# Graph transformer attention layer with layer norm, skip weights and feed-forward tail

A Trainium2 kernel in Tile, and a series of changes to it. Each change is traced through the code, then its result is given.

The kernel first folds weights head by head: the SP queue loads 256-row pairs, ScalarE with VectorE or GpSimd splits them into high and low parts, TensorE accumulates products in PSUM banks, and `evac` stores them as scaled float16 pairs. Generators advanced between those matmuls normalise `x` into `table` and plan edge groups. A loop over `NQ` = 44 group quartets then gathers node rows, transposes them, and runs `scores`, `softmax`, `zsum` and `ztrans`, with `u_work` and the tails interleaved; a fallback branch covers graphs that the plan does not fit. Every PSUM tag has one slot, so a new tile of a tag waits until each access to the earlier tile is done, and Tile derives all semaphores from the traced accesses.

## The inputs

The reference program's inputs, by name, type and shape:

~~~text
x: float32 [1250, 512]
src: int32 [20000]
dst: int32 [20000]
L0_gnn_Wq: float32 [512, 2048]
L0_gnn_bq: float32 [2048]
L0_gnn_Wk: float32 [512, 2048]
L0_gnn_bk: float32 [2048]
L0_gnn_Wv: float32 [512, 2048]
L0_gnn_bv: float32 [2048]
L0_gnn_Wskip: float32 [512, 2048]
L0_gnn_bskip: float32 [2048]
L0_gnn_Wlin: float32 [2048, 512]
L0_gnn_blin: float32 [512]
L0_gnn_gamma: float32 [512]
L0_gnn_beta: float32 [512]
L0_ffn_and_w1: float32 [160, 160]
L0_ffn_and_b1: float32 [160]
L0_ffn_and_w2: float32 [160, 160]
L0_ffn_and_b2: float32 [160]
L0_ffn_or_w1: float32 [160, 160]
L0_ffn_or_b1: float32 [160]
L0_ffn_or_w2: float32 [160, 160]
L0_ffn_or_b2: float32 [160]
L0_ffn_xor_w1: float32 [160, 160]
L0_ffn_xor_b1: float32 [160]
L0_ffn_xor_w2: float32 [160, 160]
L0_ffn_xor_b2: float32 [160]
~~~

## The kernel

This version passes the check below. Parts that the changes do not touch are left out, as marked.

~~~python
from contextlib import ExitStack
import concourse.bass as bass
import concourse.tile as tile
from concourse import mybir
from concourse._compat import with_exitstack
F = mybir.dt.float32
R = mybir.dt.float32r
H = mybir.dt.float16
B = mybir.dt.bfloat16
I = mybir.dt.int32
AF = mybir.ActivationFunctionType
OP = mybir.AluOpType
AX = mybir.AxisListType
N, D, NH, HC, E = 1250, 512, 4, 2048, 20000
KC = D // 128
TN = 125
NT = N // TN
GD = 8
EW = 128
NB = E // EW
NC, CN, CG = 4, 313, 44
NG = NC * CG
NQ = NG // 4
NS = NG * GD
NU = NS // 128
PAIRS = [(0,)] + [(t, t + 1) for t in range(1, NU, 2)]
EPS = 1e-5
BIG = 1e30
ROUND = float(1.5 * 2 ** 23)
def rows(ap, offset, pattern):
    return bass.AP(tensor=ap.tensor, offset=ap.offset + offset, ap=pattern)
@with_exitstack
def graph_ffn(ctx, tc, x, src, dst, WqT, WkT, WvT, WskT, Wlin, bias4, blin,
# ... lines 34 to 36 left out
    const = ctx.enter_context(tc.tile_pool(name="const", bufs=1))
    dram = ctx.enter_context(tc.tile_pool(name="dram", bufs=1, space=bass.MemoryType.DRAM))
    PS = bass.MemoryType.PSUM
    def copy_act(o, i, **k):
        act.activation(o, i, AF.Identity, **k)
    def mm3(o, lh, ll, rh, rl, first, last):
        pe.matmul(o, lh, rh, start=first, stop=False)
        pe.matmul(o, lh, rl, start=False, stop=False)
        pe.matmul(o, ll, rh, start=False, stop=last)
    table = dram.tile([N, 2 * D], H, name="table")
    dstp = dram.tile([NB + 2, EW], I, name="dstp")
    srcp = dram.tile([NB + 2, EW], I, name="srcp")
    pd = dram.tile([10, 128], F, name="pd")
    bnd = dram.tile([2, 256], F, name="bnd")
    reld = dram.tile([2, 128, EW], H, name="reld")
    idxT = const.tile([128, 256], I, name="idxT")
    jp = idxT[:, :128]
    pool.iota(jp, pattern=[[1, 128]], base=0, channel_multiplier=-1)
    identf = const.tile([128, 128], F, name="identf")
    dve.tensor_scalar(identf, jp, 0.0, None, op0=OP.is_equal)
    identh = const.tile([128, 128], H, name="identh")
    dve.tensor_scalar(identh, jp, 0.0, None, op0=OP.is_equal)
    pid = const.tile([128, 1], I, name="pid")
    pool.iota(pid, pattern=[[1, 1]], base=0, channel_multiplier=1)
    t8 = const.tile([128, 2], I, name="t8")
    dve.tensor_scalar(t8[:, 0:1], pid, 2, 7, op0=OP.logical_shift_right, op1=OP.bitwise_and)
    dve.tensor_scalar(t8[:, 1:2], pid, 3, None, op0=OP.bitwise_and)
    drow = const.tile([128, 1], F, name="drow")
    dve.tensor_copy(drow, t8[:, 0:1])
    hcol = const.tile([128, 1], F, name="hcol")
    dve.tensor_copy(hcol, t8[:, 1:2])
    h4 = const.tile([128, NH], F, name="h4")
    pool.iota(h4, pattern=[[1, NH]], base=0, channel_multiplier=0, allow_small_or_imprecise_dtypes=True)
    hmask = const.tile([128, NH], F, name="hmask")
    dve.tensor_scalar(hmask, h4, hcol, None, op0=OP.is_equal)
    s32 = const.tile([128, 4], I, name="s32")
    dve.tensor_scalar(s32[:, 0:1], pid, 31, None, op0=OP.bitwise_and)
    dve.tensor_scalar(s32[:, 1:2], pid, 5, None, op0=OP.logical_shift_right)
    s32f = const.tile([128, 2], F, name="s32f")
    dve.tensor_copy(s32f, s32[:, :2])
    selq = const.tile([128, 128], F, name="selq")
    pool.iota(selq, pattern=[[1, 32], [0, NH]], base=0, channel_multiplier=0, allow_small_or_imprecise_dtypes=True)
    dve.tensor_scalar(selq, selq, s32f[:, 0:1], None, op0=OP.is_equal)
    blk = const.tile([128, 4], F, name="blk")
    dve.tensor_scalar(blk, h4, s32f[:, 1:2], None, op0=OP.is_equal)
    zer = const.tile([128, 16], F, name="zer")
    dve.memset(zer, 0.0)
    g8 = const.tile([128, 2], F, name="g8")
    pool.iota(g8, pattern=[[128 * GD, 2]], base=0, channel_multiplier=GD, allow_small_or_imprecise_dtypes=True)
    d8 = const.tile([128, GD], F, name="d8")
    pool.iota(d8, pattern=[[1, GD]], base=0, channel_multiplier=0, allow_small_or_imprecise_dtypes=True)
    nthr = const.tile([128, 10], F, name="nthr")
    pool.iota(nthr, pattern=[[128, 10]], base=0, channel_multiplier=1, allow_small_or_imprecise_dtypes=True)
    w16 = const.tile([128, 4, 16], F, name="w16")
    pool.iota(w16, pattern=[[0, 4], [1, 16]], base=-16, channel_multiplier=0, allow_small_or_imprecise_dtypes=True)
    i16 = const.tile([128, 16], F, name="i16")
    pool.iota(i16, pattern=[[1, 16]], base=0, channel_multiplier=0, allow_small_or_imprecise_dtypes=True)
    gam = const.tile([128, D], F, name="gam")
    bet = const.tile([128, D], F, name="bet")
    w2b = const.tile([128, 480], F, name="w2b")
    b2b = const.tile([128, 2, 3], F, name="b2b")
    w18 = const.tile([18, 480], R, name="w18")
    bvW = const.tile([128, D], F, name="bvW")
    c0b = const.tile([128, D], F, name="c0b")
    slot = const.tile([128, 3, 16], F, name="slot")
    sloti = const.tile([128, 2, 16], I, name="sloti")
    seen = const.tile([1, 1], I, name="seen")
    sbT = const.tile([128, 4, NU], F, name="sbT")
    nrm = const.tile([128, NH, 2, 3], F, name="nrm")
    nrv = const.tile([128, 3, NH, 2], F, name="nrv")
    scA = const.tile([128, 2, NH], F, name="scA")
    scM = const.tile([128, 2, NH + 1], F, name="scM")
    scB = const.tile([128, 4, NH], F, name="scB")
    scR = const.tile([128, 3], F, name="scR")
    scO = const.tile([128, 2], F, name="scO")
    scZ = const.tile([128, NH], F, name="scZ")
    ubs = const.tile([128, KC, NH], F, name="ubs")
    bqk = const.tile([128, NH], F, name="bqk")
    XN = {c: const.tile([128, 2 * KC, 256], H, name=f"xn{c}") for c in range(2)}
    XV = {}
    m16 = ctx.enter_context(tc.tile_pool(name="m16", bufs=1, side="right"))
    mhi = m16.tile([128, KC, NH + 1, D], H, name="mhi")
    mlo = m16.tile([128, KC, NH + 1, D], H, name="mlo")
    a16p = ctx.enter_context(ExitStack())
    a16 = a16p.enter_context(tc.tile_pool(name="a16", bufs=1, side="right"))
    ahi = a16.tile([128, KC, NH, D], H, name="ahi")
    alo = a16.tile([128, KC, NH, D], H, name="alo")
    wb16 = a16.tile([128, KC, 2, NH], H, name="wb16")
    psp = ctx.enter_context(ExitStack())
    ps = psp.enter_context(tc.tile_pool(name="ps", bufs=1, space=PS))
    stg = ctx.enter_context(ExitStack())
    st = stg.enter_context(tc.tile_pool(name="st", bufs=4, side="left"))
    s1p = stg.enter_context(ExitStack())
    s1 = s1p.enter_context(tc.tile_pool(name="s1", bufs=1, side="left"))
    ones = st.tile([128, 128], F, name="ones", bufs=1)
    dve.memset(ones, 1.0)
    def bank(k, shape, dt=F):
        return ps.tile(shape, dt, name=f"b{k}" if k < 7 else "misc")
    squares = []
    def load_pair(w, r0, side, sq, bias=(), diag=None):
        raw = st.tile([128, 2, D], F, name="raw", bufs=3)
        sp.dma_start(raw, w[r0:r0 + 256, :].rearrange("(t p) d -> p t d", p=128))
        if diag is not None:
            for t in range(2):
                v = raw[:, t, (diag + t) * 128:(diag + t + 1) * 128]
                dve.tensor_add(v, v, identf)
        hi = st.tile([128, 2, D], R, name=side + "hi")
        lo = st.tile([128, 2, D], R, name=side + "lo")
        copy_act(hi, raw)
        (pool if w in (WskT,Wlin) else dve).tensor_sub(lo, raw, hi.bitcast(F))
        squares.append((raw, sq))
        for b in bias:
            bias_sum(b[0], raw, *b[1:])
        return hi, lo
    def square():
        while squares:
            raw, sq = squares.pop(0)
            jk = st.tile([128, 2 * D], B, name="jk", bufs=1)
            act.activation(jk, raw.rearrange("p t d -> p (t d)"), AF.Square, accum_out=sq)
    bqs = st.tile([128, NH, KC, 16], R, name="bqs", bufs=1)
    bks = st.tile([128, NH, KC, 16], R, name="bks", bufs=1)
    blr = st.tile([1, D], F, name="blr", bufs=1)
    pool.dma_start(blr, blin)
    brow = s1.tile([64, 128], F, name="pk")
    pool.dma_start(brow, bias4)
    last = s1.tile([1, NB], I, name="last")
    pool.dma_start(last, rows(dst, EW - 1, [[E, 1], [EW, NB]]))
    NPAD = (NB + 2) * EW - E
    pool.dma_start(dstp.rearrange("(o a) b -> o (a b)", o=1)[:, :E], dst.rearrange("(o a) -> o a", o=1))
    pool.dma_start(srcp.rearrange("(o a) b -> o (a b)", o=1)[:, :E], src.rearrange("(o a) -> o a", o=1))
    padi = s1.tile([1, 2, 2 * EW], I, name="cur")
    pool.memset(padi[:, 0], 2000)
    pool.memset(padi[:, 1], 0)
    for k, e in enumerate((dstp, srcp)):
        pool.dma_start(e.rearrange("(o a) b -> o (a b)", o=1)[:, E:], padi[:, k, :NPAD])
    pcol = bank(7, [128, 64])
    pe.transpose(pcol, brow, identf[:64, :64])
    colf = s1.tile([128, 4, NH, KC], F, name="colf")
    dve.tensor_copy(colf.rearrange("p a b c -> p (a b c)"), pcol)
    zb = s1.tile([128, NH * KC * 16], F, name="oth")
    dve.memset(zb, 0.0)
    for v, tl in ((0, bqs), (1, bks)):
        dve.tensor_copy(tl.rearrange("p a b c -> p (a b c)"), zb)
        for h in range(NH):
            r = 8 * v + 2 * h
            dve.tensor_copy(tl[:, h, :, r], colf[:, v, h, :])
            dve.tensor_sub(tl[:, h, :, r + 1], colf[:, v, h, :], tl.bitcast(F)[:, h, :, r])
    def bias_sum(acc, raw, v, h, c):
        for t in range(2):
            b = colf[:, v, h, c + t:c + t + 1]
            if h == c == t == 0:
                dve.tensor_scalar(acc, raw[:, t], b, None, op0=OP.mult)
            else:
                dve.scalar_tensor_tensor(acc, raw[:, t], b, acc, op0=OP.mult, op1=OP.add)
    bsq = s1.tile([128, 3, NH, KC], F, name="bsq")
    dve.tensor_mul(bsq[:, :2], colf[:, :2], colf[:, :2])
    dve.tensor_scalar(bsq[:, 0], bsq[:, 0], 1.0 / D, None, op0=OP.mult)
    dve.tensor_scalar(bsq[:, 1], bsq[:, 1], 1.0 / 64, None, op0=OP.mult)
    dve.tensor_reduce(nrm[:, :, :, 2].rearrange("p h k -> p k h"), bsq[:, :2], axis=AX.X, op=OP.add)
    dve.tensor_mul(bsq[:, 2], colf[:, 0], colf[:, 1])
    bqc = s1.tile([128, NH], F, name="bqc")
    dve.tensor_reduce(bqc, bsq[:, 2], axis=AX.X, op=OP.add)
    def bound(dst, k, a, b):
        t = s1.tile([128, 4], F, name="bnd", bufs=2)
        ti = t.bitcast(I)
        dve.tensor_mul(t[:, 0:1], a, b)
        dve.tensor_scalar(t[:, 0:1], t[:, 0:1], 1e-30, 1e30, op0=OP.max, op1=OP.min)
        dve.tensor_scalar(ti[:, 1:2], ti[:, 0:1], 23, None, op0=OP.logical_shift_right)
        dve.tensor_scalar(ti[:, 1:2], ti[:, 1:2], 129.0, None, op0=OP.add)
        di = dst.bitcast(I)
        dve.tensor_scalar(di[:, 1, k:k + 1], ti[:, 1:2], 1, 23, op0=OP.logical_shift_right,
                          op1=OP.logical_shift_left)
        dve.tensor_scalar(di[:, 0, k:k + 1], di[:, 1, k:k + 1], -1.0, float((254 + 15) << 23), op0=OP.mult,
                          op1=OP.add)
    def sums(src_, n, k=7):
        p = bank(k, [128, n])
        pe.matmul(p, ones, src_, start=True, stop=True)
        return p
    def newton(v, y, a):
        dve.tensor_scalar(y.bitcast(I), v.bitcast(I), 1, None, op0=OP.logical_shift_right)
        dve.tensor_scalar(y.bitcast(I), y.bitcast(I), -1.0, float(0x5F3759DF), op0=OP.mult, op1=OP.add)
        c = 1.0
        for _ in range(3):
            if v.shape[-1] == 1:
                dve.scalar_tensor_tensor(a, y, v, y, op0=OP.mult, op1=OP.mult)
            else:
                dve.tensor_mul(a, y, y)
                dve.tensor_mul(a, a, v)
            dve.scalar_tensor_tensor(y, a, 3.0 * c * c, y, op0=OP.subtract, op1=OP.mult)
            c *= -2.0 * c * c
        return 1.0 / c
    def norm_in():
        XS = {}
        def load(b):
            if b < NT // 2:
                XS[b] = s1.tile([TN, 2, D], F, name="xs", bufs=2)
                pool.dma_start(XS[b], x[2 * b * TN:2 * (b + 1) * TN, :].rearrange("(t p) d -> p t d", p=TN))
# ... lines 234 to 236 left out
        for b in range(NT // 2):
            mv = s1.tile([TN, 2, 2], F, name="mv", bufs=2)
            nr = s1.tile([TN, 3, 2], F, name="nr", bufs=2)
            xs = XS.pop(b)
            for k in range(2):
                bs = s1.tile([TN, 6], F, name="bs", bufs=2)
# ... lines 243 to 250 left out
            pk = s1.tile([TN, 2, 2, D], H, name="pk")
# ... lines 252 to 258 left out
    def plan():
        g16 = s1.tile([128, 128], F, name="g16")
        pool.iota(g16, pattern=[[1, 16], [0, GD]], base=0, channel_multiplier=0, allow_small_or_imprecise_dtypes=True)
        gq = s1.tile([128, 3], I, name="gq")
# ... lines 263 to 265 left out
        gf = s1.tile([128, 3], F, name="gf")
        dve.tensor_copy(gf, gq)
        dve.tensor_scalar(g16, g16, gf[:, 0:1], None, op0=OP.is_equal)
        gm = s1.tile([128, 8], F, name="gm")
        dve.tensor_scalar(gm, d8, gf[:, 1:2], None, op0=OP.is_equal)
        ck = s1.tile([NC * GD, 8], F, name="ck")
        cki = s1.tile([NC * GD, 2], I, name="cki")
# ... lines 273 to 279 left out
        cn = s1.tile([NC, 1], F, name="cn")
        dve.tensor_scalar(cn, pid[:NC, :], float(CN), None, op0=OP.mult)
        dm = s1.tile([128, GD], F, name="dm")
        dve.tensor_scalar(dm, d8, gf[:, 2:3], None, op0=OP.is_equal)
        lastf = s1.tile([1, NB], F, name="junk")
# ... lines 285 to 287 left out
        lb = s1.tile([128, NB], H, name="lb")
        copy_act(lb, pb)
        junk = s1.tile([128, NB], F, name="junk")
        yield
        def count(o, e, thr):
            w = e.shape[-1]
            dve.scalar_tensor_tensor(junk[:, :w], e, thr, one_w[:, :w], op0=OP.is_lt, op1=OP.mult, accum_out=o)
        one_w = s1.tile([128, NB], B, name="one_w")
        dve.memset(one_w, 1.0)
        pc = s1.tile([128, 2, 10], F, name="pc")
# ... lines 298 to 301 left out
        pi = s1.tile([128, 10], I, name="pi")
        dve.tensor_copy(pi, pc[:, 0])
        pw = s1.tile([128, 10, EW], I, name="wi")
# ... lines 305 to 316 left out
        pn = s1.tile([NC * GD, 5, w], F, name="wi")
# ... lines 318 to 332 left out
        cu = s1.tile([NC, CG + 1], F, name="cu")
# ... lines 334 to 340 left out
        bn = s1.tile([NC, 2, CG], F, name="bn")
# ... lines 342 to 345 left out
        bc = s1.tile([128, 2, 2], F, name="bc")
# ... lines 347 to 349 left out
        bi = s1.tile([128, 2], I, name="bi")
        dve.tensor_copy(bi, bc[:, 0, :])
        wp = s1.tile([128, 2], F, name="wp")
# ... lines 353 to 357 left out
        ci = s1.tile([128, 2], I, name="ci")
        dve.tensor_copy(ci, wp)
        wi = s1.tile([128, 2, 2, EW], I, name="wi")
# ... lines 361 to 366 left out
        rel = s1.tile([128, 2, EW], H, name="rel")
# ... lines 368 to 370 left out
        ge = s1.tile([128, 2, EW], H, name="ge")
        dve.tensor_scalar(ge, rel, 0.0, None, op0=OP.is_ge)
        cs = s1.tile([128, 2], F, name="cs")
# ... lines 374 to 377 left out
        fl = s1.tile([128, 1], F, name="fl")
# ... lines 379 to 386 left out
        v8 = s1.tile([128, GD], F, name="v8", bufs=2)
        sl = s1.tile([128, 2, 2, GD], F, name="sl")
# ... lines 389 to 396 left out
        def to_slots(v, n, k0):
            mv = s1.tile([128, 2, n, 8, GD], F, name=f"mv{n}")
            for g in range(2):
                dve.tensor_tensor(mv[:, g], v[:, g, :, None, :].to_broadcast([128, n, 8, GD]),
                                  gm[:, None, :, None].to_broadcast([128, n, 8, GD]), op=OP.mult)
            p = bank(6, [128, 2, n, 8, GD])
            for g in range(2):
                pe.matmul(p[:, g].rearrange("p k t d -> p (k t d)"), g16, mv[:, g].rearrange("p k t d -> p (k t d)"),
                          start=True, stop=True)
            for g in range(2):
                dve.tensor_tensor(mv[:, g], p[:, g], dm[:, None, None, :].to_broadcast([128, n, 8, GD]), op=OP.mult)
                dve.tensor_reduce(slot[:, k0:k0 + n, 8 * g:8 * g + 8], mv[:, g], axis=AX.X, op=OP.add)
# ... lines 409 to 411 left out
        srch = s1.tile([128, 2, EW], H, name="srch")
# ... lines 413 to 418 left out
        ct = s1.tile([128, 2, 1, GD], F, name="ct")
# ... lines 420 to 427 left out
    def ffn_weights():
        w1r = s1.tile([18, 480], F, name="pk")
# ... lines 430 to 440 left out
        hi = s1.tile([18, 480], R, name="xs", bufs=2)
        dve.tensor_copy(hi, w1r)
        lo = s1.tile([18, 480], F, name="xs", bufs=2)
        dve.tensor_sub(lo, w1r, hi.bitcast(F))
        pm = s1.tile([18, 3], F, name="pm")
# ... lines 446 to 454 left out
    def scales_a(pub):
        rw = st.tile([16, D], F, name="raw", bufs=3)
# ... lines 457 to 460 left out
        b = s1.tile([128, 2, KC, NH], F, name="bcol")
# ... lines 462 to 466 left out
        def each(k):
            return scB[:, None, k].to_broadcast([128, KC, NH])
# ... lines 469 to 472 left out
        t = s1.tile([128, NH], F, name="hm")
# ... lines 474 to 478 left out
    def chain(*gs):
        for g in gs:
            yield from g
    plan_work = chain(plan())
    norm_work = chain(norm_in(), ffn_weights())
    def advance(g, n=1):
        for _ in range(n):
            next(g, None)
    def evac(hi, lo, p, s):
        copy_act(hi, p, scale=s)
        dve.scalar_tensor_tensor(lo, p, s, hi, op0=OP.mult, op1=OP.subtract)
    LP, MV, MW, MS = {}, {}, {}, {}
    def load_a(u):
        h, c2 = divmod(u, 2)
        r0 = h * D + c2 * 256
        LP[u] = (load_pair(WqT, r0, "L", nrm[:, h, 0, c2:c2 + 1]), load_pair(WkT, r0, "R", nrm[:, h, 1, c2:c2 + 1]))
    def load_first():
        raw = [st.tile([128, 2, D], F, name="raw", bufs=3) for _ in range(2)]
        pr = [[st.tile([128, 2, D], R, name=side + k) for k in ("hi", "lo")] for side in "LR"]
        for t in range(2):
            for r, (hi, lo), w in zip(raw, pr, (WqT, WkT)):
                sp.dma_start(r[:, t], w[128 * t:128 * t + 128, :])
                copy_act(hi[:, t], r[:, t])
                dve.tensor_sub(lo[:, t], r[:, t], hi[:, t].bitcast(F))
        for k in range(2):
            squares.append((raw[k], nrm[:, 0, k, 0:1]))
        LP[0] = pr
    def load_v(h, c2):
        r0 = h * D + c2 * 256
        MV[h, c2] = load_pair(WvT, r0, "L", nrv[:, 0, h, c2:c2 + 1])
        MW[h, c2] = load_pair(Wlin, r0, "R", nrv[:, 1, h, c2:c2 + 1],
                              [(bvW, 2, h, 2 * c2), (c0b, 3, h, 2 * c2)], 2 * c2 if h == 0 else None)
    def load_s(h, c2):
        MS[h, c2] = load_pair(WskT, h * D + c2 * 256, "L", nrv[:, 2, h, c2:c2 + 1])
    load_first()
    load_a(1)
    square()
    pub = bank(5, [16, D])
    nb = 0
    for h in range(NH):
        pa = [bank((nb + i) % 5, [128, D]) for i in range(KC)]
        nb += KC
        for c2 in range(2):
            u = 2 * h + c2
            if u + 2 < 2 * NH:
                load_a(u + 2)
            else:
                load_v(0, u + 2 - 2 * NH)
            if u >= 2 * NH - 2:
                square()
            (qh, ql), (kh, kl) = LP.pop(u)
            for c in range(2):
                cc = 2 * c2 + c
                f, e = (h == 0 and cc == 0), (h == NH - 1 and cc == KC - 1)
                if cc == KC - 1:
                  with tc.high_priority(offset=150):
                    p = sums(nrm[:, h].rearrange("p a b -> p (a b)"), 6)
                    n2 = s1.tile([128, 2], F, name="n2", bufs=2)
                    dve.tensor_reduce(n2, p.rearrange("p (a b) -> p a b", b=3), axis=AX.X, op=OP.add)
                    bound(scA, h, n2[:, 0:1], n2[:, 1:2])
                for i in range(KC):
                    s = slice(i * 128, (i + 1) * 128)
                    mm3(pa[i], qh[:, c, s], ql[:, c, s], kh[:, c], kl[:, c], cc == 0, cc == KC - 1)
                pe.matmul(pub, bqs[:, h, cc, :], kh[:, c], start=f, stop=False)
                pe.matmul(pub, bqs[:, h, cc, :], kl[:, c], start=False, stop=False)
                pe.matmul(pub, bks[:, h, cc, :], qh[:, c], start=False, stop=False)
                pe.matmul(pub, bks[:, h, cc, :], ql[:, c], start=False, stop=e)
                if cc == KC - 1:
                  with tc.high_priority(offset=150):
                    for i in range(KC):
                        evac(ahi[:, i, h, :], alo[:, i, h, :], pa[i], scA[:, 0, h:h + 1])
                if c == 1:
                    square()
                advance(norm_work)
                advance(plan_work, 4)
    advance(norm_work)
    scales_a(pub)
    psk = [bank(2 + i, [128, D]) for i in range(KC)]
    nb = 0
    for h in range(NH):
        pairs = [MV.pop((h, k)) for k in range(2)], [MW.pop((h, k)) for k in range(2)]
        V = [(a[:, c], b[:, c]) for a, b in pairs[0] for c in range(2)]
        W = [(a[:, c], b[:, c]) for a, b in pairs[1] for c in range(2)]
        for i in range(KC):
# ... lines 563 to 567 left out
            if i == 0:
              with tc.high_priority(offset=150):
                pn = bank(nb % 2, [128, 2, 2])
                nb += 1
                for k in range(2):
                    pe.matmul(pn[:, k], ones, nrv[:, k, h, :], start=True, stop=True)
                n2 = s1.tile([128, 2], F, name="n2", bufs=2)
                dve.tensor_reduce(n2, pn, axis=AX.X, op=OP.add)
                bound(scM, h, n2[:, 0:1], n2[:, 1:2])
            p = bank(nb % 2, [128, D])
            nb += 1
            for c in range(KC):
                mm3(p, V[c][0][:, s], V[c][1][:, s], W[c][0], W[c][1], c == 0, c == KC - 1)
            with tc.high_priority(offset=150):
                evac(mhi[:, i, h, :], mlo[:, i, h, :], p, scM[:, 0, h:h + 1])
            advance(norm_work)
            advance(plan_work, 4)
        for c2 in range(2):
            if h + 1 < NH:
# ... lines 587 to 589 left out
            for c in range(2):
                cc = 2 * c2 + c
                f, e = (h == 0 and cc == 0), (h == NH - 1 and cc == KC - 1)
                for i in range(KC):
                    s = slice(i * 128, (i + 1) * 128)
                    mm3(psk[i], sh[:, c, s], sl[:, c, s], W[cc][0], W[cc][1], f, e)
                advance(plan_work, 4)
    advance(norm_work, 1000)
    advance(plan_work, 1000)
    pn = bank(nb % 2, [128, 2, 2 * NH])
    nb += 1
    for k in range(2):
        pe.matmul(pn[:, k], ones, nrv[:, 1 + k].rearrange("p h b -> p (h b)"), start=True, stop=True)
    n2 = s1.tile([128, 2], F, name="n2", bufs=2)
    dve.tensor_reduce(n2, pn, axis=AX.X, op=OP.add)
    bound(scM, NH, n2[:, 0:1], n2[:, 1:2])
    bm = s1.tile([128, 4], F, name="bm")
    dve.tensor_reduce(bm[:, 0:1], scM[:, 1], axis=AX.X, op=OP.max)
    dve.tensor_reduce(bm[:, 1:2], scM[:, 0], axis=AX.X, op=OP.min)
    dve.tensor_copy(scO[:, 0:1], bm[:, 1:2])
    dve.tensor_scalar(scO[:, 1:2], bm[:, 0:1], 2.0 ** -23, None, op0=OP.mult)
    zz = s1.tile([128, NH], F, name="hm")
    dve.tensor_scalar(zz, scM[:, 0, :NH], bm[:, 0:1], 2.0 ** -3, op0=OP.mult, op1=OP.mult)
    dve.tensor_mul(zz, zz, hmask)
    dve.tensor_reduce(scR[:, 2:3], zz, axis=AX.X, op=OP.add)
    dve.tensor_scalar(scZ, scM[:, 1, :NH], bm[:, 1:2], 2.0 ** -27, op0=OP.mult, op1=OP.mult)
    dve.tensor_scalar(gam, gam, -1.0 / 8192, None, op0=OP.mult)
    s1p.close()
    def load_xn(T, xg):
        pool.indirect_dma_start(out=xg, out_offset=None, in_=table,
                                in_offset=bass.IndirectOffsetOnAxis(ap=sloti[:, 0, T:T + 1], axis=0))
        sp.dma_start_transpose(XV[T], xg)
    def views(c):
        for k, T in enumerate(PAIRS[c]):
            XV[T] = XN[c][:, :, 128 * k:128 * k + 128]
    for c in range(2):
        xg = st.tile([128, 2, 2 * D], H, name="raw", bufs=3)
# ... lines 627 to 638 left out
    gs = gp.enter_context(tc.tile_pool(name="gs", bufs=2, side="left"))
    UT, X, XT, SP_, MK, PP, RDN, PT, ZS, ZT, FP = ({} for _ in range(11))
    def qbk(nt, xv):
        p = bank(7, [128, 2, 8])
        for k in range(nt):
            n = slice(128 * k, 128 * k + 128)
            for i in range(KC):
                pe.matmul(p[:, k, :NH], xv[:, KC + i, n], wb16[:, i, 0, :], start=(i == 0), stop=False,
                          skip_group_check=True)
            for i in range(KC):
                pe.matmul(p[:, k, :], xv[:, i, n], wb16[:, i].rearrange("p a b -> p (a b)"),
                          start=False, stop=(i == KC - 1), skip_group_check=True)
        sb = gs.tile([128, 2, 2, NH], F, name="sb", bufs=1)
        copy_act(sb[:, :nt].rearrange("p k a h -> p k (a h)"), p[:, :nt], scale=0.25)
        dve.tensor_add(sb[:, :nt, 0], sb[:, :nt, 0], sb[:, :nt, 1])
        dve.tensor_add(sb[:, :nt, 0], sb[:, :nt, 0], bqk[:, None, :].to_broadcast([128, nt, NH]))
        return sb[:, :nt, 0]
    def u_block(j, h, nt, xv, ut, nb):
        nn = 128 * nt
        p = bank(nb % 2, [128, 256])
        js = slice(j * 128, (j + 1) * 128)
        for i in range(KC):
            mm3(p[:, :nn], ahi[:, i, h, js], alo[:, i, h, js], xv[:, i, :nn], xv[:, KC + i, :nn], i == 0, i == KC - 1)
        tm = gs.tile([128, 256], F, name="tm")
        tv, pv = (a[:, :nn].rearrange("p (t n) -> p t n", n=128) for a in (tm, p))
        kw = dict(scale=2.0 ** -13, bias=ubs[:, j, h:h + 1])
        copy_act(tv, pv, **kw)
        copy_act(ut[:, :nt, j, 0, :, h], pv, **kw)
        dve.tensor_sub(ut[:, :nt, j, 1, :, h], tv, ut[:, :nt, j, 0, :, h])
    def u_work(c):
        t0, nt = PAIRS[c][0], len(PAIRS[c])
        ut = gs.tile([128, 2, KC, 2, 128, NH], H, name="ut")
        for k in range(nt):
            UT[t0 + k] = ut[:, k]
        xv = XN[c]
        for j in range(KC):
            for h in range(NH):
                u_block(j, h, nt, xv, ut, j * NH + h)
                if (j, h) == (1, 0):
                    sb1 = qbk(nt, xv)
                    sbk = gs.tile([128, 4, 2, NH], F, name="sbk", bufs=1)
                    for k in range(nt):
                        dve.tensor_tensor(sbk[:, :, k], sb1[:, None, k].to_broadcast([128, 4, NH]),
                                          blk[:, :, None].to_broadcast([128, 4, NH]), op=OP.mult)
                    p = bank(7, [128, 4, 2, NH])
                    for k in range(nt):
                        pe.matmul(p[:, :, k], selq, sbk[:, :, k], start=True, stop=True)
                    for k in range(nt):
                        dve.tensor_mul(sbk[:, :, k], p[:, :, k], hmask[:, None, :].to_broadcast([128, 4, NH]))
                    dve.tensor_reduce(sbT[:, :, t0:t0 + nt], sbk[:, :, :nt], axis=AX.X, op=OP.add)
                yield
    def gather(q):
        for k in range(4):
            g = 4 * q + k
            X[g] = gs.tile([128, 2 * D], H, name="xe", bufs=12)
            pool.indirect_dma_start(out=X[g], out_offset=None, in_=table,
                                    in_offset=bass.IndirectOffsetOnAxis(ap=idxT[:, g:g + 1], axis=0))
    def xpose(q):
        for k in range(4):
            g = 4 * q + k
            XT[g] = gs.tile([128, 2 * KC, 128], H, name="xt", bufs=8)
            sp.dma_start_transpose(XT[g], X[g])
    def masks(q):
        mk = gs.tile([128, 4, EW], B, name="mk")
        mr = mk.bitcast(H)
        for k in range(4):
            sp.dma_start(mr[:, k, :], rows(reld, 4 * (q + k) * EW, [[EW, 4], [0, 32], [1, EW]]))
        dve.tensor_scalar(mk, mr, drow, -BIG, op0=OP.not_equal, op1=OP.mult)
        for k in range(4):
            MK[q + k] = mk[:, k, :]
    def scores(q):
        p = bank(2 + q % 2, [128, 3, EW])
        SP_[q] = p
        xv = [XT[4 * q + k].rearrange("p (l c) e -> p c l e", l=2) for k in range(4)]
        t, ql = divmod(q, 4)
        def u(k, j, l):
            return UT[t][:, j, l, 32 * ql + GD * k:32 * ql + GD * k + GD, :].rearrange("p n h -> p (n h)")
        def both(j, stop):
            for k in range(4):
                pe.matmul(p[32 * k:32 * k + 32, :2, :], u(k, j, 0), xv[k][:, j], start=(j == 0), stop=stop,
                          skip_group_check=True)
        def high(j):
            for k in range(4):
                pe.matmul(p[32 * k:32 * k + 32, 0, :], u(k, j, 1), xv[k][:, j, 0, :], start=False,
                          stop=False, skip_group_check=True)
        for j in range(KC):
            if j < KC - 1:
                both(j, False)
                high(j)
            else:
                high(j)
                both(j, True)
    def softmax(q):
        p = SP_[q]
        t1 = gs.tile([128, EW], F, name="t1", bufs=1)
        dve.scalar_tensor_tensor(t1, p[:, 0, :], sbT[:, q % 4, q // 4:q // 4 + 1], MK.pop(q), op0=OP.add, op1=OP.add)
        c = gs.tile([128, 4], F, name="c4", bufs=4)
        dve.tensor_tensor_reduce(t1, p[:, 1, :], t1, scale=1.0, scalar=-3e38, op0=OP.add, op1=OP.max,
                                 accum_out=c[:, 0:1])
        dve.tensor_scalar(c[:, 1:2], c[:, 0:1], -BIG / 10, scR[:, 1:2], op0=OP.max, op1=OP.mult)
        PP[q] = gs.tile([128, EW], F, name="pp")
        act.activation(PP[q], t1, AF.Exp, scale=scR[:, 0:1], bias=c[:, 1:2], accum_out=c[:, 2:3])
        dve.tensor_scalar(c[:, 2:3], c[:, 2:3], 0.5, scR[:, 2:3], op0=OP.max, op1=OP.mult)
        dve.reciprocal(c[:, 3:4], c[:, 2:3])
        RDN[q] = c[:, 3:4]
    def ptrans(q):
        p = SP_.pop(q)[:, 2, :]
        pe.transpose(p, PP.pop(q), identf)
        th = gs.tile([128, 128], H, name="th")
        tl = gs.tile([128, 128], H, name="tl")
        copy_act(th, p, scale=4096.0)
        dve.scalar_tensor_tensor(tl, p, 4096.0, th, op0=OP.mult, op1=OP.subtract)
        PT[q] = (th, tl)
    def zsum(q):
        th, tl = PT.pop(q)
        p = bank(4, [128, D])
        xv = [X.pop(4 * q + k) for k in range(4)]
        for s, (w, l) in enumerate(((th, 0), (th, 1), (tl, 0))):
            for k in range(4):
                pe.matmul(p[32 * k:32 * k + 32], w[:, 32 * k:32 * k + 32], xv[k][:, D * l:D * l + D],
                          start=(s == 0), stop=(s == 2), skip_group_check=True)
        ZS[q] = gs.tile([128, D], F, name="zs")
        copy_act(ZS[q], p, scale=RDN.pop(q))
    def ztrans(q):
        p = bank(5, [128, KC, 128])
        zs = ZS.pop(q)
        for i in range(KC):
            pe.transpose(p[:, i, :], zs[:, i * 128:(i + 1) * 128], identf)
        t, ql = divmod(q, 4)
        if ql == 0:
            ZT[t] = (gs.tile([128, KC, 4, 128], H, name="zh"), gs.tile([128, KC, 4, 128], H, name="zl"))
        zh, zl = ZT[t]
        copy_act(zh[:, :, ql, :], p)
        dve.tensor_sub(zl[:, :, ql, :], p, zh[:, :, ql, :])
    def tail_mm(t):
        p = bank(0 if t == NU - 1 else 6, [128, D])
        wide = None
        if t in (NU - 2, NU - 1):
            if t == NU - 2:
                FP["end"] = gs.tile([128, 2, 3, D], F, name="ut")
            wide = FP["end"][:, t - NU + 2]
            first_part(t, wide)
        zh, zl = (z.rearrange("p c g (d h) -> p c (g d) h", h=NH) for z in ZT.pop(t))
        k = 0
        for h in (NH, *range(NH)):
            for i in range(KC):
                if h < NH:
                    lh, ll = zh[:, i, :, h], zl[:, i, :, h]
                else:
                    lh, ll = XV[t][:, i], XV[t][:, KC + i]
                mm3(p, lh, ll, mhi[:, i, h, :], mlo[:, i, h, :], k == 0, k == 5 * KC - 1)
                k += 1
                yield
        rests.append(tail_rest(t, p, wide))
    def norm_col(hx):
        bs = gs.tile([128, 6], F, name="bs2")
        mv = gs.tile([128, 4], F, name="mv2")
        dve.bn_stats(bs, hx)
        dve.bn_aggr(mv[:, :2], bs)
        dve.tensor_scalar(mv[:, 1:2], mv[:, 1:2], EPS, None, op0=OP.add)
        return mv[:, 0:1], mv[:, 2:3], newton(mv[:, 1:2], mv[:, 2:3], mv[:, 3:4])
    def first_part(t, wide):
        if wide is None:
            xt, ha, xd = (gs.tile([128, D], F, name=n, bufs=1) for n in ("xin", "ha", "xd"))
        else:
            xt, ha, xd = (wide[:, k, :] for k in range(3))
        pool.indirect_dma_start(out=xt, out_offset=None, in_=x,
                                in_offset=bass.IndirectOffsetOnAxis(ap=sloti[:, 0, t:t + 1], axis=0))
        dve.scalar_tensor_tensor(ha, bvW, slot[:, 2, t:t + 1], c0b, op0=OP.mult, op1=OP.add)
        pool.tensor_add(xt, xt, bet)
        FP[t] = xt, ha, xd
    def tail_rest(t, p, wide):
# ... lines 811 to 825 left out
        bt = gs.tile([128, 4, 16], F, name="bt", bufs=1)
        dve.scalar_tensor_tensor(bt, xd[:, 16:80].rearrange("p (a b) -> p a b", b=16), 0.5, w16, op0=OP.is_gt,
                                 op1=OP.mult)
        fi = gs.tile([128, 4, 4], F, name="fi")
        dve.tensor_reduce(fi[:, 0, :], bt, axis=AX.X, op=OP.min)
        dve.tensor_scalar(fi[:, 1, :], fi[:, 0, :], 0.0, 16.0, op0=OP.is_lt, op1=OP.mult)
        in6 = gs.tile([128, 2, 6], F, name="in6")
# ... lines 833 to 837 left out
        inp = gs.tile([128, 2, 3, 6], R, name="inp")
# ... lines 839 to 845 left out
        inT = gs.tile([18, 2, 128], R, name="inT", bufs=1)
        copy_act(inT, pi)
        yield
        y = gs.tile([128, 2, 3], F, name="y")
        scr = gs.tile([128, 160], F, name="scr", bufs=1)
# ... lines 851 to 858 left out
        w = gs.tile([128, 8], F, name="w8")
# ... lines 860 to 867 left out
        rs_ = gs.tile([128, 2], F, name="res")
# ... lines 869 to 872 left out
        oh = gs.tile([128, 2, 16], F, name="oh")
# ... lines 874 to 881 left out
    def step(q):
        while q:
            try:
                next(q[0])
                return
            except StopIteration:
                q.pop(0)
    def fill(k, r=0):
        for _ in range(k):
            step(tails)
        for _ in range(r):
            step(rests)
    XN[2] = gs.tile([128, 2 * KC, 256], H, name="xn2", bufs=1)
    def load_pair_xn(c):
        if c > 2:
            XN[c] = XN[c - 3]
        views(c)
        for T in PAIRS[c]:
            load_xn(T, gs.tile([128, 2 * D], H, name="xe", bufs=12))
    uw = u_work(0)
    gather(0)
    advance(uw, 2)
    gather(1)
    xpose(0)
    advance(uw, 100)
    for q in range(NQ + 2):
        c = (q + 4) // 8
        first, end, pace = q in (0, 8 * c - 4), q == 8 * c + 3, 1 if c else 2
        if first and c + 1 < len(PAIRS):
            uw = u_work(c + 1)
        if end and c + 2 < len(PAIRS):
            load_pair_xn(c + 2)
        if True:
            if q + 2 < NQ:
                gather(q + 2)
            if q % 4 == 0 and q < NQ:
                masks(q)
            if q + 1 < NQ:
# ... lines 920 to 922 left out
        fill(1, 1)
        advance(uw, pace)
        if True:
            if q < NQ:
                scores(q)
                softmax(q)
        fill(2, 1)
        advance(uw, pace)
        if True:
            if 0 < q <= NQ:
                zsum(q - 1)
        fill(2, 1)
        if True:
            if 1 < q:
                ztrans(q - 2)
        if 1 < q and (q - 2) % 4 == 3:
            tails.append(tail_mm((q - 2) // 4))
        if end:
            advance(uw, 100)
    while tails or rests:
        fill(1, 1)
    gp.close()
    found = nc.values_load(seen[0:1, 0:1], min_val=0, max_val=1)
    with tc.If(found == 0):
        with ExitStack() as fb:
            gs = fb.enter_context(tc.tile_pool(name="fs", bufs=1, side="left"))
            CW = (NB + 2) * EW // 128
            ei = gs.tile([128, 2, CW], I, name="ei")
            for k, e in enumerate((dstp, srcp)):
                sp.dma_start(ei[:, k, :], e.rearrange("a b -> (a b)").rearrange("(p c) -> p c", p=128))
            ef = gs.tile([128, 2, CW], F, name="ef")
            dve.tensor_copy(ef, ei)
            io = gs.tile([128, 1280], F, name="io")
            pool.iota(io, pattern=[[1, 1280]], base=0, channel_multiplier=0, allow_small_or_imprecise_dtypes=True)
            xa = gs.tile([TN, NT, 2 * D], H, name="xa")
            for k in range(NT):
                sp.dma_start(xa[:, k, :], table[k * TN:(k + 1) * TN, :])
            cols = ((0, 512), (512, 512), (1024, N - 1024))
            xf = gs.tile([128, 2 * KC, 1280], H, name="xf")
            for t in range(10):
                xg = gs.tile([128, 2 * D], H, name="xg")
                pool.indirect_dma_start(out=xg, out_offset=None, in_=table,
                                        in_offset=bass.IndirectOffsetOnAxis(ap=sloti[:, 0, t:t + 1], axis=0))
                sp.dma_start_transpose(xf[:, :, t * 128:(t + 1) * 128], xg)
            for t in range((N + 127) // 128):
                XV[t] = xf[:, :, t * 128:(t + 1) * 128]
                sbn = qbk(1, xf[:, :, t * 128:(t + 1) * 128])
                ut = gs.tile([128, 1, KC, 2, 128, NH], H, name="ut")
                for j in range(KC):
                    for h in range(NH):
                        u_block(j, h, 1, xf[:, :, t * 128:(t + 1) * 128], ut, h)
                ut = ut[:, 0]
                pn = [bank(k, [128, 512]) for k in range(3)]
                for c in range(CW):
                    os = gs.tile([128, N], B, name="os", bufs=2)
                    dve.tensor_scalar(os, io[:, :N], ef[:, 1, c:c + 1], None, op0=OP.is_equal)
                    od = gs.tile([128, 128], B, name="od", bufs=2)
                    dve.tensor_scalar(od, io[:, t * 128:(t + 1) * 128], ef[:, 0, c:c + 1], None, op0=OP.is_equal)
                    for k, (a, w) in enumerate(cols):
                        pe.matmul(pn[k][:, :w], od, os[:, a:a + w], start=(c == 0), stop=(c == CW - 1))
                cn = gs.tile([128, N], F, name="cn")
                for k, (a, w) in enumerate(cols):
                    copy_act(cn[:, a:a + w], pn[k][:, :w])
                mk = gs.tile([128, N], F, name="mk")
# ... lines 987 to 989 left out
                zh = gs.tile([128, KC, 4, 128], H, name="zh")
                zl = gs.tile([128, KC, 4, 128], H, name="zl")
                ZT[t] = (zh, zl)
                for h in range(NH):
                    s_ = gs.tile([128, N], F, name="s_")
# ... lines 995 to 1001 left out
                    c = gs.tile([128, 4], F, name="c4")
# ... lines 1003 to 1012 left out
                    for k in range(NT):
                        p = bank(7, [TN, 128])
                        pe.transpose(p, s_[:, k * TN:(k + 1) * TN], identf)
                        th = gs.tile([TN, 128], H, name="th", bufs=2)
                        tl = gs.tile([TN, 128], H, name="tl", bufs=2)
# ... lines 1018 to 1020 left out
                    zs = gs.tile([128, D], F, name="zs")
# ... lines 1022 to 1031 left out
_OUTS = [((N, D), 'float32')]
def kernel(**inputs):
# ... lines 1034 to 1054 left out
    for name, a in feeds.items():
        a = _np.ascontiguousarray(a)
        arrays[f"in_{name}_dram"] = a
        args.append(nc.dram_tensor(f"in_{name}_dram", a.shape, _mybir.dt.from_np(a.dtype), kind="ExternalInput").ap())
    for i, (shape, dtype) in enumerate(_OUTS):
        args.append(nc.dram_tensor(f"out_{i}_dram", shape, _mybir.dt.from_np(_np.dtype(dtype)), kind="ExternalOutput").ap())
# ... lines 1061 to 1065 left out
~~~

## The check

Each version is built for the chip and then run in the instruction-level simulator with its race detector on. The run must end, and the outputs must be finite and agree with the reference within bounds. A version can fail by a data race (a PSUM bank conflict among them), a semaphore race, a deadlock, NaN or inf, wrong values, a read of memory that it has not written, or a refusal by the build. The simulator fills memory that was never written with NaN and refuses most reads of bytes that still belong to an earlier tile. Tile gives a tile its slot at its first write; tiles of one tag take their slots in the order in which the code first writes them, while other ready work may be reordered; a deadlock over slots is found when the kernel is built.

## Change 1, to the kernel above

This one passes the check and is taken as given; some later changes start from it.

~~~diff
--- before.py
+++ after.py
@@ -49,6 +49,16 @@
     pd = dram.tile([10, 128], F, name="pd")
     bnd = dram.tile([2, 256], F, name="bnd")
     reld = dram.tile([2, 128, EW], H, name="reld")
+    psp = ctx.enter_context(ExitStack())
+    ps = psp.enter_context(tc.tile_pool(name="ps", bufs=1, space=PS))
+    m16 = ctx.enter_context(tc.tile_pool(name="m16", bufs=1, side="right"))
+    mhi = m16.tile([128, KC, NH + 1, D], H, name="mhi")
+    mlo = m16.tile([128, KC, NH + 1, D], H, name="mlo")
+    warm = mlo[:, 0, 0, :]
+    dve.memset(warm, 0.0)
+    pw = ps.tile([128, D], F, name="b6")
+    for k in range(8):
+        pe.matmul(pw, warm[:, :128], warm, start=True, stop=True)
     idxT = const.tile([128, 256], I, name="idxT")
     jp = idxT[:, :128]
     pool.iota(jp, pattern=[[1, 128]], base=0, channel_multiplier=-1)
@@ -114,16 +124,11 @@
     bqk = const.tile([128, NH], F, name="bqk")
     XN = {c: const.tile([128, 2 * KC, 256], H, name=f"xn{c}") for c in range(2)}
     XV = {}
-    m16 = ctx.enter_context(tc.tile_pool(name="m16", bufs=1, side="right"))
-    mhi = m16.tile([128, KC, NH + 1, D], H, name="mhi")
-    mlo = m16.tile([128, KC, NH + 1, D], H, name="mlo")
     a16p = ctx.enter_context(ExitStack())
     a16 = a16p.enter_context(tc.tile_pool(name="a16", bufs=1, side="right"))
     ahi = a16.tile([128, KC, NH, D], H, name="ahi")
     alo = a16.tile([128, KC, NH, D], H, name="alo")
     wb16 = a16.tile([128, KC, 2, NH], H, name="wb16")
-    psp = ctx.enter_context(ExitStack())
-    ps = psp.enter_context(tc.tile_pool(name="ps", bufs=1, space=PS))
     stg = ctx.enter_context(ExitStack())
     st = stg.enter_context(tc.tile_pool(name="st", bufs=4, side="left"))
     s1p = stg.enter_context(ExitStack())
@@ -133,8 +138,15 @@
     def bank(k, shape, dt=F):
         return ps.tile(shape, dt, name=f"b{k}" if k < 7 else "misc")
     squares = []
+    nraw = [0]
+    def raw_tile():
+        nraw[0] += 1
+        k = nraw[0] % 5
+        if k < 2:
+            return XN[k].bitcast(F).rearrange("p a (b c) -> p (a b) c", c=128).rearrange("p (t k) c -> p t (k c)", t=2)
+        return st.tile([128, 2, D], F, name="raw", bufs=3)
     def load_pair(w, r0, side, sq, bias=(), diag=None):
-        raw = st.tile([128, 2, D], F, name="raw", bufs=3)
+        raw = raw_tile()
         sp.dma_start(raw, w[r0:r0 + 256, :].rearrange("(t p) d -> p t d", p=128))
         if diag is not None:
             for t in range(2):
@@ -213,8 +225,7 @@
         pe.matmul(p, ones, src_, start=True, stop=True)
         return p
     def newton(v, y, a):
-        dve.tensor_scalar(y.bitcast(I), v.bitcast(I), 1, None, op0=OP.logical_shift_right)
-        dve.tensor_scalar(y.bitcast(I), y.bitcast(I), -1.0, float(0x5F3759DF), op0=OP.mult, op1=OP.add)
+        dve.tensor_scalar(y.bitcast(I), v.bitcast(I), -0.5, float(0x5F3759DF), op0=OP.mult, op1=OP.add)
         c = 1.0
         for _ in range(3):
             if v.shape[-1] == 1:
@@ -493,7 +504,7 @@
         r0 = h * D + c2 * 256
         LP[u] = (load_pair(WqT, r0, "L", nrm[:, h, 0, c2:c2 + 1]), load_pair(WkT, r0, "R", nrm[:, h, 1, c2:c2 + 1]))
     def load_first():
-        raw = [st.tile([128, 2, D], F, name="raw", bufs=3) for _ in range(2)]
+        raw = [raw_tile() for _ in range(2)]
         pr = [[st.tile([128, 2, D], R, name=side + k) for k in ("hi", "lo")] for side in "LR"]
         for t in range(2):
             for r, (hi, lo), w in zip(raw, pr, (WqT, WkT)):
@@ -697,7 +708,13 @@
         for k in range(4):
             g = 4 * q + k
             XT[g] = gs.tile([128, 2 * KC, 128], H, name="xt", bufs=8)
-            sp.dma_start_transpose(XT[g], X[g])
+            if q >= 40 and k == 3:
+                p = bank(g % 2, [128, 2 * KC, 128], H)
+                for i in range(2 * KC):
+                    pe.transpose(p[:, i], X[g][:, 128 * i:128 * i + 128], identh)
+                dve.tensor_copy(XT[g], p)
+            else:
+                sp.dma_start_transpose(XT[g], X[g])
     def masks(q):
         mk = gs.tile([128, 4, EW], B, name="mk")
         mr = mk.bitcast(H)
~~~

## Change 2, on top of change 1

~~~diff
--- before.py
+++ after.py
@@ -181,10 +181,15 @@
     pool.memset(padi[:, 1], 0)
     for k, e in enumerate((dstp, srcp)):
         pool.dma_start(e.rearrange("(o a) b -> o (a b)", o=1)[:, E:], padi[:, k, :NPAD])
-    pcol = bank(7, [128, 64])
+    pcol = bank(6, [128, 64])
     pe.transpose(pcol, brow, identf[:64, :64])
     colf = s1.tile([128, 4, NH, KC], F, name="colf")
     dve.tensor_copy(colf.rearrange("p a b c -> p (a b c)"), pcol)
+    bsq = s1.tile([128, 3, NH, KC], F, name="bsq")
+    dve.tensor_mul(bsq[:, :2], colf[:, :2], colf[:, :2])
+    dve.tensor_scalar(bsq[:, 0], bsq[:, 0], 1.0 / D, None, op0=OP.mult)
+    dve.tensor_scalar(bsq[:, 1], bsq[:, 1], 1.0 / 64, None, op0=OP.mult)
+    dve.tensor_reduce(nrm[:, :, :, 2].rearrange("p h k -> p k h"), bsq[:, :2], axis=AX.X, op=OP.add)
     zb = s1.tile([128, NH * KC * 16], F, name="oth")
     dve.memset(zb, 0.0)
     for v, tl in ((0, bqs), (1, bks)):
@@ -208,18 +213,20 @@
     dve.tensor_mul(bsq[:, 2], colf[:, 0], colf[:, 1])
     bqc = s1.tile([128, NH], F, name="bqc")
     dve.tensor_reduce(bqc, bsq[:, 2], axis=AX.X, op=OP.add)
-    def bound(dst, k, a, b):
-        t = s1.tile([128, 4], F, name="bnd", bufs=2)
-        ti = t.bitcast(I)
-        dve.tensor_mul(t[:, 0:1], a, b)
-        dve.tensor_scalar(t[:, 0:1], t[:, 0:1], 1e-30, 1e30, op0=OP.max, op1=OP.min)
-        dve.tensor_scalar(ti[:, 1:2], ti[:, 0:1], 23, None, op0=OP.logical_shift_right)
-        dve.tensor_scalar(ti[:, 1:2], ti[:, 1:2], 129.0, None, op0=OP.add)
-        di = dst.bitcast(I)
-        dve.tensor_scalar(di[:, 1, k:k + 1], ti[:, 1:2], 1, 23, op0=OP.logical_shift_right,
-                          op1=OP.logical_shift_left)
+    def bound(dst, k, p):
+        t = s1.tile([128, 2], F, name="bnd", bufs=2)
+        ti, di = t.bitcast(I), dst.bitcast(I)
+        dve.tensor_copy(t[:, 0:1], p[:, 0:1])
+        dve.tensor_mul(t[:, 0:1], t[:, 0:1], p[:, 1:2])
+        dve.tensor_scalar(ti[:, 1:2], ti[:, 0:1], 0.5, float(129 << 22), op0=OP.mult, op1=OP.add)
+        dve.tensor_scalar(di[:, 1, k:k + 1], ti[:, 1:2], 0xFF << 23, None, op0=OP.bitwise_and)
         dve.tensor_scalar(di[:, 0, k:k + 1], di[:, 1, k:k + 1], -1.0, float((254 + 15) << 23), op0=OP.mult,
                           op1=OP.add)
+    def total(parts, k):
+        p = bank(k, [128, 2])
+        for i, v in enumerate(parts):
+            pe.matmul(p, ones, v, start=(i == 0), stop=(i == len(parts) - 1))
+        return p
     def sums(src_, n, k=7):
         p = bank(k, [128, n])
         pe.matmul(p, ones, src_, start=True, stop=True)
@@ -524,10 +531,10 @@
     load_first()
     load_a(1)
     square()
-    pub = bank(5, [16, D])
+    pub = bank(7, [16, D])
     nb = 0
     for h in range(NH):
-        pa = [bank((nb + i) % 5, [128, D]) for i in range(KC)]
+        pa = [bank((nb + i) % 6, [128, D]) for i in range(KC)]
         nb += KC
         for c2 in range(2):
             u = 2 * h + c2
@@ -543,10 +550,7 @@
                 f, e = (h == 0 and cc == 0), (h == NH - 1 and cc == KC - 1)
                 if cc == KC - 1:
                   with tc.high_priority(offset=150):
-                    p = sums(nrm[:, h].rearrange("p a b -> p (a b)"), 6)
-                    n2 = s1.tile([128, 2], F, name="n2", bufs=2)
-                    dve.tensor_reduce(n2, p.rearrange("p (a b) -> p a b", b=3), axis=AX.X, op=OP.add)
-                    bound(scA, h, n2[:, 0:1], n2[:, 1:2])
+                    bound(scA, h, total([nrm[:, h, :, j] for j in (1, 0, 2)], 6))
                 for i in range(KC):
                     s = slice(i * 128, (i + 1) * 128)
                     mm3(pa[i], qh[:, c, s], ql[:, c, s], kh[:, c], kl[:, c], cc == 0, cc == KC - 1)
@@ -578,14 +582,9 @@
             s = slice(i * 128, (i + 1) * 128)
             if i == 0:
               with tc.high_priority(offset=150):
-                pn = bank(nb % 2, [128, 2, 2])
+                bound(scM, h, total([nrv[:, 0:2, h, j] for j in (1, 0)], (0, 1, 7)[nb % 3]))
                 nb += 1
-                for k in range(2):
-                    pe.matmul(pn[:, k], ones, nrv[:, k, h, :], start=True, stop=True)
-                n2 = s1.tile([128, 2], F, name="n2", bufs=2)
-                dve.tensor_reduce(n2, pn, axis=AX.X, op=OP.add)
-                bound(scM, h, n2[:, 0:1], n2[:, 1:2])
-            p = bank(nb % 2, [128, D])
+            p = bank((0, 1, 7)[nb % 3], [128, D])
             nb += 1
             for c in range(KC):
                 mm3(p, V[c][0][:, s], V[c][1][:, s], W[c][0], W[c][1], c == 0, c == KC - 1)
@@ -607,13 +606,8 @@
                 advance(plan_work, 4)
     advance(norm_work, 1000)
     advance(plan_work, 1000)
-    pn = bank(nb % 2, [128, 2, 2 * NH])
+    bound(scM, NH, total([nrv[:, 1:3, h, j] for h in (3, 2, 1, 0) for j in (1, 0)], (0, 1, 7)[nb % 3]))
     nb += 1
-    for k in range(2):
-        pe.matmul(pn[:, k], ones, nrv[:, 1 + k].rearrange("p h b -> p (h b)"), start=True, stop=True)
-    n2 = s1.tile([128, 2], F, name="n2", bufs=2)
-    dve.tensor_reduce(n2, pn, axis=AX.X, op=OP.add)
-    bound(scM, NH, n2[:, 0:1], n2[:, 1:2])
     bm = s1.tile([128, 4], F, name="bm")
     dve.tensor_reduce(bm[:, 0:1], scM[:, 1], axis=AX.X, op=OP.max)
     dve.tensor_reduce(bm[:, 1:2], scM[:, 0], axis=AX.X, op=OP.min)
@@ -666,7 +660,7 @@
         return sb[:, :nt, 0]
     def u_block(j, h, nt, xv, ut, nb):
         nn = 128 * nt
-        p = bank(nb % 2, [128, 256])
+        p = bank((0, 1, 7)[nb % 3], [128, 256])
         js = slice(j * 128, (j + 1) * 128)
         for i in range(KC):
             mm3(p[:, :nn], ahi[:, i, h, js], alo[:, i, h, js], xv[:, i, :nn], xv[:, KC + i, :nn], i == 0, i == KC - 1)
@@ -701,13 +695,13 @@
     def gather(q):
         for k in range(4):
             g = 4 * q + k
-            X[g] = gs.tile([128, 2 * D], H, name="xe", bufs=12)
+            X[g] = gs.tile([128, 2 * D], H, name="xe", bufs=14)
             pool.indirect_dma_start(out=X[g], out_offset=None, in_=table,
                                     in_offset=bass.IndirectOffsetOnAxis(ap=idxT[:, g:g + 1], axis=0))
     def xpose(q):
         for k in range(4):
             g = 4 * q + k
-            XT[g] = gs.tile([128, 2 * KC, 128], H, name="xt", bufs=8)
+            XT[g] = gs.tile([128, 2 * KC, 128], H, name="xt", bufs=6)
             if q >= 40 and k == 3:
                 p = bank(g % 2, [128, 2 * KC, 128], H)
                 for i in range(2 * KC):
@@ -914,7 +908,7 @@
             XN[c] = XN[c - 3]
         views(c)
         for T in PAIRS[c]:
-            load_xn(T, gs.tile([128, 2 * D], H, name="xe", bufs=12))
+            load_xn(T, gs.tile([128, 2 * D], H, name="xe", bufs=14))
     uw = u_work(0)
     gather(0)
     advance(uw, 2)
~~~

The change computes bsq and nrm's bias term earlier as well, rewrites bound around a new total, reassigns PSUM banks, and resizes xe and xt. Two things are to be checked: whether pub can hold the misc bank until scales_a without a circular wait, and whether bound's unclamped exponent arithmetic gives valid powers of two in scA and scM.

`pub = bank(7, [16, D])` takes tag `misc` at head 0's first `pub` matmul and holds it past the `stop=e` matmul of head 3, until `scales_a(pub)` reads it. Each head's scale now comes from `total([nrm[:, h, :, j] for j in (1, 0, 2)], 6)`, a `b6` tile that `bound` reads in two instructions. `scA`, `evac`, the release of `pa` and then of the L and R tiles follow from it with no wait for a new `misc` tile. Head 1 uses banks 4, 5, 0, 1, and head 0's `evac` frees 0 and 1, so the loads reach u = 7 and `pub` completes. The second phase first asks for bank 7 at `nb` = 2, after `scales_a(pub)`. With six `xt` slots two tiles of `xpose(q + 1)` wait for `scores(q)`, which reads the tiles of `xpose(q)` and none of those.

`bound` multiplies sums of squares, so the sign bit is 0. With exponent field e and fraction m, `ti[:, 1:2]` is (e + m + 129) / 2 in units of 2^23, and the mask keeps E between 64 and 192 for every e from 0 to 255. VectorE's fp32 rounding can only carry to the next exponent inside that range. `di[:, 0]` holds (269 - E) << 23, an exact multiple with exponent 77 to 205. Both rows are normal powers of two.

Verdict: it passes the check.

Result: the version passed the check.

## Change 3, on top of change 1

~~~diff
--- before.py
+++ after.py
@@ -578,14 +578,14 @@
             s = slice(i * 128, (i + 1) * 128)
             if i == 0:
               with tc.high_priority(offset=150):
-                pn = bank(nb % 2, [128, 2, 2])
+                pn = bank((0, 1, 7)[nb % 3], [128, 2, 2])
                 nb += 1
                 for k in range(2):
                     pe.matmul(pn[:, k], ones, nrv[:, k, h, :], start=True, stop=True)
                 n2 = s1.tile([128, 2], F, name="n2", bufs=2)
                 dve.tensor_reduce(n2, pn, axis=AX.X, op=OP.add)
                 bound(scM, h, n2[:, 0:1], n2[:, 1:2])
-            p = bank(nb % 2, [128, D])
+            p = bank((0, 1, 7)[nb % 3], [128, D])
             nb += 1
             for c in range(KC):
                 mm3(p, V[c][0][:, s], V[c][1][:, s], W[c][0], W[c][1], c == 0, c == KC - 1)
@@ -607,7 +607,7 @@
                 advance(plan_work, 4)
     advance(norm_work, 1000)
     advance(plan_work, 1000)
-    pn = bank(nb % 2, [128, 2, 2 * NH])
+    pn = bank((0, 1, 7)[nb % 3], [128, 2, 2 * NH])
     nb += 1
     for k in range(2):
         pe.matmul(pn[:, k], ones, nrv[:, 1 + k].rearrange("p h b -> p (h b)"), start=True, stop=True)
@@ -666,7 +666,7 @@
         return sb[:, :nt, 0]
     def u_block(j, h, nt, xv, ut, nb):
         nn = 128 * nt
-        p = bank(nb % 2, [128, 256])
+        p = bank((0, 1, 7)[nb % 3], [128, 256])
         js = slice(j * 128, (j + 1) * 128)
         for i in range(KC):
             mm3(p[:, :nn], ahi[:, i, h, js], alo[:, i, h, js], xv[:, i, :nn], xv[:, KC + i, :nn], i == 0, i == KC - 1)
@@ -701,13 +701,13 @@
     def gather(q):
         for k in range(4):
             g = 4 * q + k
-            X[g] = gs.tile([128, 2 * D], H, name="xe", bufs=12)
+            X[g] = gs.tile([128, 2 * D], H, name="xe", bufs=14)
             pool.indirect_dma_start(out=X[g], out_offset=None, in_=table,
                                     in_offset=bass.IndirectOffsetOnAxis(ap=idxT[:, g:g + 1], axis=0))
     def xpose(q):
         for k in range(4):
             g = 4 * q + k
-            XT[g] = gs.tile([128, 2 * KC, 128], H, name="xt", bufs=8)
+            XT[g] = gs.tile([128, 2 * KC, 128], H, name="xt", bufs=6)
             if q >= 40 and k == 3:
                 p = bank(g % 2, [128, 2 * KC, 128], H)
                 for i in range(2 * KC):
@@ -914,7 +914,7 @@
             XN[c] = XN[c - 3]
         views(c)
         for T in PAIRS[c]:
-            load_xn(T, gs.tile([128, 2 * D], H, name="xe", bufs=12))
+            load_xn(T, gs.tile([128, 2 * D], H, name="xe", bufs=14))
     uw = u_work(0)
     gather(0)
     advance(uw, 2)
~~~

The change rotates the second weight phase and u_block over banks 0, 1 and 7, and sets xe to 14 buffers and xt to 6. Two things are to be checked: whether six xt slots let xpose(q + 1) and scores(q) proceed without a circular wait, and whether bank 7's tiles in u_block, qbk and the tails are each released before the next needs it.

`xpose(0)` fills four of six `xt` slots. Of the four tiles of `xpose(q + 1)`, two take the free slots and two wait for tiles that `scores(q)` reads. `scores(q)` needs the four tiles of `xpose(q)`, `UT[t]` and bank `2 + q % 2`, all produced earlier and none by `xpose(q + 1)`. Its matmuls therefore run and free the slots, so the wait has one direction. Each `xe` and `xt` slot is 2048 bytes per partition, and 14 + 6 equals the earlier 12 + 8.

A `u_block` tile is read in the same call by two `copy_act`. At (1, 0), `nb` is 4, bank 1; `qbk` then uses bank 7, read into `sb`, and the `selq` tile that follows in bank 7 is computed from that `sb`. For c ≥ 1 the `ut` slot that `u_work(c + 1)` writes from q = 8c - 4 was last read by `scores(8c - 5)`. A tail t enters at q = 4t + 5 and depends on `UT[t]`, finished under `end` or before the loop, so its release needs no later `u_block`. In the weight phase `tensor_reduce` frees `pn`, and `evac` frees `p` using a scale from that earlier `pn`.

Verdict: it passes the check.

Result: the version passed the check.

## Change 4, on top of change 2

~~~diff
--- before.py
+++ after.py
@@ -205,11 +205,6 @@
                 dve.tensor_scalar(acc, raw[:, t], b, None, op0=OP.mult)
             else:
                 dve.scalar_tensor_tensor(acc, raw[:, t], b, acc, op0=OP.mult, op1=OP.add)
-    bsq = s1.tile([128, 3, NH, KC], F, name="bsq")
-    dve.tensor_mul(bsq[:, :2], colf[:, :2], colf[:, :2])
-    dve.tensor_scalar(bsq[:, 0], bsq[:, 0], 1.0 / D, None, op0=OP.mult)
-    dve.tensor_scalar(bsq[:, 1], bsq[:, 1], 1.0 / 64, None, op0=OP.mult)
-    dve.tensor_reduce(nrm[:, :, :, 2].rearrange("p h k -> p k h"), bsq[:, :2], axis=AX.X, op=OP.add)
     dve.tensor_mul(bsq[:, 2], colf[:, 0], colf[:, 1])
     bqc = s1.tile([128, NH], F, name="bqc")
     dve.tensor_reduce(bqc, bsq[:, 2], axis=AX.X, op=OP.add)
~~~

The change deletes the later allocation of bsq and its repeated squares, scalings and reduction, leaving the earlier block as the only one. Two things are to be checked: whether bsq[:, 2] and the bqc reduction use a bsq tile that still owns its slot, and whether the earlier block alone fills nrm[:, :, :, 2] before total reads it.

The remaining `bsq = s1.tile([128, 3, NH, KC], F, name="bsq")` stands right after `colf` is filled and has three planes. Planes 0 and 1 receive the squares, are scaled in place by `1.0 / D` and `1.0 / 64`, and are reduced. Plane 2 is written later by `dve.tensor_mul(bsq[:, 2], colf[:, 0], colf[:, 1])` and read by the reduction into `bqc`. The Python name still refers to that one tile, and a tile is released only after all its accesses, these two included. The slot taken at the first square is therefore still its own, and the two accesses are ordered as write and read.

`dve.tensor_reduce(nrm[:, :, :, 2].rearrange("p h k -> p k h"), bsq[:, :2], ...)` writes 2 × 4 columns, one for each side and head, which is the whole of `nrm[:, :, :, 2]`. Its inputs come from `colf`, and the loop that builds `bqs` and `bks` between the two spots only reads `colf`. The first `total([nrm[:, h, :, j] for j in (1, 0, 2)], 6)` is traced much later, at head 0's `cc == KC - 1`, so Tile orders that read after the write. The values are those the deleted lines recomputed.

Verdict: it passes the check.

Result: the version passed the check.

## Change 5, on top of change 1

~~~diff
--- before.py
+++ after.py
@@ -527,7 +527,7 @@
     pub = bank(5, [16, D])
     nb = 0
     for h in range(NH):
-        pa = [bank((nb + i) % 5, [128, D]) for i in range(KC)]
+        pa = [bank((0, 1, 2, 3, 4, 7)[(nb + i) % 6], [128, D]) for i in range(KC)]
         nb += KC
         for c2 in range(2):
             u = 2 * h + c2
@@ -585,7 +585,7 @@
                 n2 = s1.tile([128, 2], F, name="n2", bufs=2)
                 dve.tensor_reduce(n2, pn, axis=AX.X, op=OP.add)
                 bound(scM, h, n2[:, 0:1], n2[:, 1:2])
-            p = bank(nb % 2, [128, D])
+            p = bank((0, 1, 7)[nb % 3], [128, D])
             nb += 1
             for c in range(KC):
                 mm3(p, V[c][0][:, s], V[c][1][:, s], W[c][0], W[c][1], c == 0, c == KC - 1)
~~~

The change adds bank 7 to the rotation of pa and rotates p of the second weight phase over banks 0, 1 and 7, while pn keeps nb % 2. Two things are to be checked: whether pa's hold on the misc bank and its other users' waits form no cycle, and whether pn and p release each shared bank before its next tile is written.

`def sums(src_, n, k=7)` takes the column count second, so `sums(nrm[:, h].rearrange("p a b -> p (a b)"), 6)` asks for six columns in the default bank 7, tag `misc`, which has one slot. Head 0 has `nb` = 0 and banks 0 to 3; its `sums` tile gets `misc` and gives it back after `tensor_reduce`. Head 1 has `nb` = 4 and list indices 4, 5, 0, 1, so `pa[1]` is bank 7 and takes `misc` at `cc` = 0. At `cc == KC - 1` head 1's `sums` needs `misc`. `pa[1]` frees it only after `evac`, `evac` reads `scA[:, 0, h:h + 1]`, `bound` writes that from `n2`, and `n2` is reduced from the `sums` tile. One slot closes the circle. `pa[0]` in bank 4 awaits the same scale, so head 2, on banks 2, 3, 4, 7, is stuck at bank 4 too. `high_priority` changes order, not this dependence.

In the second phase `tensor_reduce` frees `pn`, and `evac` frees `p` with a scale from a `pn` written before it. At h = 3 `pn` (`nb` = 15) and `p` (`nb` = 16) both use bank 1, in that order. This place holds, but the schedule never gets there.

Verdict: it deadlocks.

Result: the version deadlocked.

~~~text
DeadlockException: Deadlock detected!
Tile misc_656 (needed by I-657, InstMatmult from kernel.py::225) is waiting for a slot of tag 'misc' (without tag= or offset=, a tile's tag is its name) of pool 'ps' (bufs=1); all of that tag's slots are held by misc_512.
Tile b4_715 (needed by I-735, InstMatmult from kernel.py::43) is waiting for a slot of tag 'b4' (without tag= or offset=, a tile's tag is its name) of pool 'ps' (bufs=1); all of that tag's slots are held by b4_511.
Tile Lhi_972 (needed by I-974, InstActivation from kernel.py::41) is waiting for a slot of tag 'Lhi' (without tag= or offset=, a tile's tag is its name) of pool 'st' (bufs=4); all of that tag's slots are held by Lhi_517, Lhi_619, Lhi_719, Lhi_850.
[cut]
~~~

## Change 6, on top of change 3

~~~diff
--- before.py
+++ after.py
@@ -701,13 +701,13 @@
     def gather(q):
         for k in range(4):
             g = 4 * q + k
-            X[g] = gs.tile([128, 2 * D], H, name="xe", bufs=14)
+            X[g] = gs.tile([128, 2 * D], H, name="xe", bufs=12)
             pool.indirect_dma_start(out=X[g], out_offset=None, in_=table,
                                     in_offset=bass.IndirectOffsetOnAxis(ap=idxT[:, g:g + 1], axis=0))
     def xpose(q):
         for k in range(4):
             g = 4 * q + k
-            XT[g] = gs.tile([128, 2 * KC, 128], H, name="xt", bufs=6)
+            XT[g] = gs.tile([128, 2 * KC, 128], H, name="xt", bufs=8)
             if q >= 40 and k == 3:
                 p = bank(g % 2, [128, 2 * KC, 128], H)
                 for i in range(2 * KC):
@@ -914,7 +914,7 @@
             XN[c] = XN[c - 3]
         views(c)
         for T in PAIRS[c]:
-            load_xn(T, gs.tile([128, 2 * D], H, name="xe", bufs=14))
+            load_xn(T, gs.tile([128, 2 * D], H, name="xe", bufs=12))
     uw = u_work(0)
     gather(0)
     advance(uw, 2)
~~~

The change sets xe back to 12 buffers at both allocation sites and xt back to 8, keeping the three-bank rotation. Two things are to be checked: whether 12 xe slots serve gather's tiles and load_xn's without a circular wait, and whether 8 xt slots fit the gs pool and hold XT for both scores(q) and xpose(q + 1).

`gather(0)`, `gather(1)` and `gather(2)` fill 12 `xe` slots. From q = 1, `gather(q + 2)` needs four while quartets q - 1, q and q + 1 hold twelve. The last reader of quartet q - 1 is `zsum(q - 1)`, which needs `PT`, derived from `softmax(q - 1)` in the previous iteration, and nothing from `gather(q + 2)`. At q = 8c + 3 `load_pair_xn(c + 2)` puts two tiles ahead of the gather; they take slots that `zsum(q - 1)` frees and return them after `dma_start_transpose`. That transpose overwrites `XN[c - 1]` for c ≥ 1. Its last tail, t = 2c - 2, entered at q = 8c - 3 and reads `XV[t]` in its first four steps. `fill` gives five tail steps per iteration and a tail has 20, so these reads fall in iteration 8c - 2. No wait turns back.

An `xt` tile is 8 × 128 × 2 = 2048 bytes per partition, and an `xe` tile 2 × 512 × 2 = 2048. The version it starts from has 14 + 6 slots and this has 12 + 8, so `gs` keeps its size. Eight slots hold four tiles for `scores(q)` and four for `xpose(q + 1)`, the latter freed by `scores(q - 1)` one iteration earlier.

Verdict: it passes the check.

Result: the version passed the check.
